# A change to a kernel

A Trainium2 kernel in raw Bass. Each change is traced through the code before it is run; then its result is given, and at the end why.

## The inputs

The reference program's inputs, by name, type and shape:

~~~text
x: float32 [128, 64, 128]
adj: float32 [64, 64]
L0_gnn_W1: float32 [128, 128]
L0_gnn_b1: float32 [128]
L0_gnn_W2: float32 [128, 128]
L0_gnn_b2: float32 [128]
L0_ffn_router_w: float32 [8, 128]
L0_ffn_w1: float32 [8, 341, 128]
L0_ffn_w2: float32 [8, 128, 341]
L0_ffn_w3: float32 [8, 341, 128]
L1_gnn_W1: float32 [256, 128]
L1_gnn_b1: float32 [256]
L1_gnn_g1: float32 [256]
L1_gnn_be1: float32 [256]
L1_gnn_W2: float32 [128, 256]
L1_gnn_b2: float32 [128]
L1_gnn_g2: float32 [128]
L1_gnn_be2: float32 [128]
L1_ffn_Wr: float32 [128, 8]
L1_ffn_W1s: float32 [128, 512]
L1_ffn_b1s: float32 [512]
L1_ffn_W2s: float32 [512, 128]
L1_ffn_b2s: float32 [128]
L1_ffn_W1p: float32 [8, 128, 512]
L1_ffn_b1p: float32 [8, 512]
L1_ffn_W2p: float32 [8, 512, 128]
L1_ffn_b2p: float32 [8, 128]
~~~

## The kernel

This version passes the check below. Parts that the changes do not touch are left out, as marked.

~~~python
import numpy as np
import concourse.bass as bass
from concourse import mybir
from contextlib import ExitStack
F32 = mybir.dt.float32
I32 = mybir.dt.int32
U32 = mybir.dt.uint32
ALU = mybir.AluOpType
ACT = mybir.ActivationFunctionType
AX = mybir.AxisListType
N = 64
P = 128
D = 128
STEPS = N - 2
HALF = N // 2
POINTS = (16, 28, 28)
MOST = max(POINTS)
PASSES = len(POINTS)
REFINE = 3
BIG = 1e15
ND, NP, NA = 12, 6, 5
LEVELS = 6
EARLY_SUMS = 108
SCALE_AT = 9
LATE_SUMS = 2 * N + 1 - EARLY_SUMS
C_ID = 0
C_ONE = C_ID + P
C_LOW = C_ONE + P
C_FLIP = C_LOW + N
C_PAIR = C_FLIP + N
C_GRID = C_PAIR + P
C_PT = C_GRID + POINTS[0]
C_DOWN = C_PT + MOST
C_J = C_DOWN + N
C_THR = C_J + 1
C_COLS = C_THR + N
def constants():
    c = np.zeros((P, C_COLS), np.float32)
    i = np.arange(P)
    c[:, C_ID:C_ID + P] = np.eye(P)
# ... lines 41 to 51 left out
    def __init__(self, eng, sem):
        self.eng, self.sem, self.n = eng, sem, 0
    def inc(self, ins):
        self.n += 1
        ins.then_inc(self.sem, 1)
        return self.n
    def chain(self, ins):
        self.eng.wait_ge(self.sem, self.inc(ins))
        return self.n
class Events:
    MADE = dict(
# ... lines 63 to 71 left out
    def __init__(self, S):
        self.sem = {name: S(f"eig_{engine}_event") for engine, names in self.MADE.items() for name in names}
        self.place = {name: i + 1 for names in self.MADE.values() for i, name in enumerate(names)}
    def on(self, name):
        return self.sem[name], 1
    def at(self, name):
        return self.sem[name], self.place[name]
def eig_memory(sb, wide):
    m = {}
    for name, shape in dict(
        A=[N, N], AT=[P, N], rowsum=[P, 4], dinv=[P, 4], dd=[P, N], L=[N, N], H=[N, N],
        Ah=[P, N], QT=[N, N], Q=[N, N], c=[N, 8], AI=[N, 2 * N],
        T=[N, N], QA=[N, N], B=[N, N], VR=[N, N], VRT=[N, N], hjunk=[N, N], SS=[N, N], VV=[N, N], YY=[N, N], F=[N, N],
        PA=[N, N], PAT=[N, N], PB=[N, N], PBT=[N, N], WA=[N, N], WB=[N, N], YTN=[N, N],
        TB=[P, N], EB=[P, N], NE2=[P, N], lim=[P, 8], xs=[P, MOST], RC=[P, MOST], cnt=[P, MOST], below=[N, P],
        JX=[P, MOST], SG=[P, 4 * MOST],
        TX1=[P, N], PV1=[P, N],
        PVC=[P, N], DM=[N, N], g=[N, N], g2=[N, N], onehot=[N, N], rf=[N, N], rb=[N, N], zf=[N, N], zb=[N, N],
        Z=[N, N], ZT=[N, N], sq=[N, N], zc=[N, 8],
        X=[N, N], XT=[N, N], R=[N, N], AX=[N, N], LD=[N, N], den=[N, N], num=[N, N], E0=[N, N], mask=[N, N], GR=[N, N], sq2=[N, N], den2=[N, N], inv=[N, N], NEB=[N, N], picks=[N, 2], chosen=[P, MOST],
        W=[N, N], sg=[N, 12], sc=[N, 24], UT2=[N, P],
    ).items():
        m[name] = sb("eg_" + name, shape)
    size = HALF * MOST
    m["picks"] = m["picks"].bitcast(U32)
# ... lines 97 to 102 left out
def at_step(k):
    trailing = N - 1 - k
    return trailing, trailing - 1
def tridiagonal_vector(nc, dve, S, E, C, m, ps):
    V, c, SS = nc.vector, m["c"], m["SS"]
    hd, hp, ha = S("hh_dve"), S("hh_pe"), S("hh_act")
    A = m["AI"][:, N:2 * N]
# ... lines 110 to 115 left out
        def done(n):
            dve.wait_ge(hd, k * ND + n)
# ... lines 118 to 150 left out
def tridiagonal_tensor(nc, pe, S, E, C, m, ps):
    T = nc.tensor
    hd, hp = S("hh_dve"), S("hh_pe")
    A = m["AI"][:, N:2 * N]
# ... lines 155 to 157 left out
        def from_column(out, rows, col, rhs):
            T.matmul(out, A[0:rows, col:col + 1].to_broadcast([rows, N]), rhs, start=True, stop=True).then_inc(hp, 1)
# ... lines 160 to 169 left out
def tridiagonal_scalar(nc, act, S, E, C, m, ps, t):
    F = nc.scalar
# ... lines 172 to 194 left out
def basis_tensor(nc, pe, S, E, C, m, ps):
    T = nc.tensor
# ... lines 197 to 233 left out
CHAIN = 2 + 4 * (HALF - 1)
def sect_at(p):
    return sum(CHAIN + (10 if n == 0 else 8 if n + 1 < PASSES else 6) for n in range(p))
def sections_vector(nc, dve, S, E, C, m, ps, t, rest):
    V = nc.vector
    TB, NE2, lim = m["TB"], m["NE2"], m["lim"]
    sect = S("sect_dve")
    for p, points in enumerate(POINTS):
        done = [sect_at(p)]
        TX, PV = m["TX"][p], m["PV"][p]
        xs, RC, JX, cnt = (m[n][:, 0:points] for n in ("xs", "RC", "JX", "cnt"))
        def link(ins):
            done[0] += 1
            ins.then_inc(sect, 1)
            dve.wait_ge(sect, done[0])
        places = C[:, C_PT:C_PT + points] if p else C[:, C_GRID:C_GRID + points]
        link(V.tensor_scalar(xs, places, lim[:, 4:5], lim[:, 3:4], ALU.mult, ALU.add))
        if p:
            dve.wait_ge(S("sect_sign"), p * HALF)
        link(V.tensor_tensor(TX, TB[:, 0:HALF].unsqueeze(2).to_broadcast([P, HALF, points]),
                             xs.unsqueeze(1).to_broadcast([P, HALF, points]), ALU.subtract))
        last = TX[:, 0, :]
        halves = (slice(0, points // 2), slice(points // 2, points))
        def step(ins):
            done[0] += 1
            ins.then_inc(sect, 1)
        for i in range(1, HALF):
# ... lines 261 to 269 left out
            if p == 1 and i == SCALE_AT:
                first_norm_scale(nc, dve, rest, S, E, t)
        dve.wait_ge(sect, done[0])
        link(V.reciprocal(RC[0:N, :], last[0:N, :]))
# ... lines 274 to 295 left out
def sections_scalar(nc, act, S, E, m, t):
    SG = m["SG"].rearrange("p (w q) -> p w q", w=4)
# ... lines 298 to 315 left out
def sections_tensor(nc, pe, S, E, C, m, ps):
    T = nc.tensor
    pair = C[:, C_PAIR:C_PAIR + P]
    SG = m["SG"].rearrange("p (w q) -> p w q", w=4)
# ... lines 320 to 334 left out
def eig_vector(nc, dve, S, E, C, m, ps, t, rest):
    UB, UTB, AHB = t["UB"], t["UTB"], t["AHB"]
    V = nc.vector
# ... lines 338 to 340 left out
    A, AT = m["A"], m["AT"]
# ... lines 342 to 386 left out
    SS, AI, F = m["SS"], m["AI"], m["F"]
# ... lines 388 to 417 left out
    ch(V.tensor_scalar(lim[:, 4:5], lim[:, 2:3], 2.0 / (N * POINTS[0] + 1), None, ALU.mult))
    sections_vector(nc, dve, S, E, C, m, ps, t, rest)
    TX, PV, RC = m["TX1"], m["PV1"], m["RC"]
    points = POINTS[-1]
# ... lines 422 to 425 left out
    a = own.inc(V.copy_predicated(m["PICK"], m["chosen"].unsqueeze(1).to_broadcast([P, HALF - 1, points]),
                                  m["PV"][-1][:, 1:HALF, :]))
    V.scalar_tensor_tensor(out=m["JX"][:, 0:points], in0=m["xs"][:, 0:points], scalar=1.0, in1=RC[:, 0:points], op0=ALU.mult,
                           op1=ALU.mult, accum_out=lim[:, 6:7]).then_inc(*E.on("lam_ready"))
    dve.wait_ge(own.sem, a)
# ... lines 431 to 440 left out
    DF, DM, NEB = m["PVC"][0:N, :], m["DM"], m["NEB"]
# ... lines 442 to 467 left out
    Z = m["Z"]
# ... lines 469 to 478 left out
    cuts, after = slice(15, 48, 16), slice(16, 49, 16)
# ... lines 480 to 569 left out
def eig_tensor(nc, pe, S, E, C, m, ps):
    T = nc.tensor
    ident, ones, flip = C[0:N, C_ID:C_ID + N], C[0:N, C_ONE:C_ONE + P], C[0:N, C_FLIP:C_FLIP + N]
    twice = C[0:N, C_PAIR:C_PAIR + P]
    def mm(out, lhsT, rhs):
        return T.matmul(out, lhsT, rhs, start=True, stop=True)
# ... lines 576 to 616 left out
    pe.wait_ge(*E.at(f"x_ready{REFINE}"))
    mm(ps[0][0:N, 0:N], m["X"][:, :], m["Q"][:, :]).then_inc(*E.on("w_ready"))
    pe.wait_ge(*E.at("ut_ready"))
    mm(ps[1][:, 0:N], m["UT2"][:, :], ident).then_inc(*E.on("blocks_ready"))
    mm(ps[2][:, 0:N], twice, m["UT2"][:, 0:N]).then_inc(*E.on("turned_blocks_ready"))
def eig_pool(nc, pool, S, m):
    pool.wait_ge(S("sect_dve"), sect_at(1))
    nc.gpsimd.memset(m["PICK"], 0.0).then_inc(S("sect_blank"), 1)
def eig_scalar(nc, act, S, E, C, m, ps, t):
    act.wait_ge(S("const_in"), 16)
    act.wait_ge(*E.at("deg_ready"))
    act.wait_ge(S("eig_dve"), 1)
    nc.scalar.activation(m["c"][:, 2:4], m["c"][:, 0:2], ACT.Sqrt).then_inc(*E.on("deg_root"))
    tridiagonal_scalar(nc, act, S, E, C, m, ps, t)
    basis_scalar(nc, act, S, E, m, ps)
    sections_scalar(nc, act, S, E, m, t)
    act.wait_ge(*E.at("znorm2"))
    nc.scalar.activation(m["zc"][:, 3:4], m["zc"][:, 2:3], ACT.Sqrt).then_inc(*E.on("znorm"))
    act.wait_ge(*E.at("turned_blocks_ready"))
    nc.scalar.copy(t["UTB"][0:N, 0:N], ps[2][0:N, 0:N]).then_inc(S("ut_half"), 1)
    nc.scalar.copy(t["UTB"][N:P, N:P], ps[2][N:P, 0:N]).then_inc(*E.on("ut_blocks"))
TILES = 16
PAIRS = 4
TOK = PAIRS * P
E8 = 8
HID0 = 341
CH0 = [(0, 128), (128, 128), (256, 85)]
CH1 = 4
EPS = 1e-5
GQ = 8
GROUPS = N // GQ
GT = GQ // PAIRS
TS = 256
TOKENS = TILES * TOK
NT = (2 * TOKENS + E8 * (TS - 1)) // TS
CAP = TOKENS + TS
ROW = P + 2
NOWHERE = 1 << 20
WB = (2 * HID0 + 3 * P, 2 * CH1 * P + CH1)
WST = (WB[0], WB[1] + P)
WSH = 2 * CH1 * P + CH1 + P
CHUNKS = (3, CH1)
BLOCKS = 10
SPLIT = (True, True)
PURE = -(-(TOKENS - E8 * (TS - 1)) // TS)
FIRSTS = (TOKENS + E8 * (TS - 1)) // TS
EARLY = 54
RING = 18
EACH = 8
ZERO = E8 * CAP * ROW // (P * BLOCKS)
K_TRI = 0
K_W8 = K_TRI + P
K_RESET = K_W8 + E8 * GQ
K_CARRY = K_RESET + 2 * E8 * GQ
K_BASE = K_CARRY + E8
K_IOTA = K_BASE + E8
K_J = K_IOTA + 32
K_J256 = K_J + 1
K_R2 = K_J256 + 1
K_OFF = K_R2 + 2
K_COLS = K_OFF + E8
def route_constants():
    c = np.zeros((P, K_COLS), np.float32)
    i = np.arange(P)
    c[:, K_TRI:K_TRI + P] = i[:, None] < i[None, :]
    c[:, K_W8:K_W8 + E8 * GQ] = np.repeat(E8 - np.arange(E8), GQ)
    c[:, K_RESET:K_RESET + 2 * E8 * GQ] = np.tile(np.arange(GQ) > 0, 2 * E8)
    c[0, K_CARRY:K_CARRY + E8] = CAP * np.arange(E8)
    c[:, K_BASE:K_BASE + E8] = CAP * np.arange(E8)
    c[:, K_IOTA:K_IOTA + 32] = TS * np.arange(32)
    c[:, K_J] = i
    c[:, K_J256] = TS * i
    c[:, K_R2] = 2 * i
    c[:, K_R2 + 1] = 2 * i + 1
    c[:, K_OFF:K_OFF + E8] = np.arange(E8)
    return c
SM = {}
def small_layout():
    at = 0
    for name, n in dict(w1g0=P, w2g0=P, b1g0=1, wr0=E8, wr1=E8, w1g1=2 * P, b1g1=2, w2g1=2 * P, b2g1=1, g1=2, be1=2,
                        g2=1, be2=1, b2row=TOK).items():
        SM[name] = (at, at + n)
        at += n
    return at
SMALL = small_layout()
def group(ap):
    return ap.rearrange("p (e q) -> p q e", e=E8)
def by_expert(ap):
    return ap.rearrange("p (e q) -> p e q", q=GQ)
def per_q(ap):
    return ap.unsqueeze(2).to_broadcast([P, GQ, E8])
ROUTED = dict(lg=TILES, lg_free=GROUPS, carried=GROUPS, rank=GROUPS, slots=2 * GROUPS, shift=GROUPS, gap=GROUPS, exp=2 * GROUPS,
              picked=GROUPS, gates=GROUPS, total=1, limits=1, limit_row=1, first=1)
SENT = [16 * N if split else 32 * N for split in SPLIT]
def due(s, lag):
    g, rest = divmod(s - lag, GT)
    return [g] if rest == 0 and 0 <= g < GROUPS else []
class Router:
    def __init__(self, nc, S, K, t, ps, layer):
        self.nc, self.S, self.K, self.t, self.layer = nc, S, K, t, layer
        self.split = SPLIT[layer]
        self.ways = 2 if self.split else 1
        self.lg, self.rank = ps[5][:, 0:E8 * GQ], ps[7][:, 0:self.ways * E8 * GQ]
        self.total, self.limit = ps[5][:, 256:256 + self.ways * E8], ps[5][:, 272:272 + NT]
    def s(self, name):
        return self.S(f"route_{name}")
    def past(self, name, n):
        return ROUTED[name] * self.layer + n
    def logits(self, pe, tile, xT):
        g = tile // GT
        if tile % GT == 0 and g >= 1:
            pe.wait_ge(self.s("lg_free"), self.past("lg_free", g))
        for q in range(PAIRS):
            at = (tile % GT) * PAIRS + q
            ins = self.nc.tensor.matmul(group(self.lg)[:, at, :], xT[:, q * P:(q + 1) * P],
                                        self.t[f"wr{self.layer}"], start=True, stop=True)
        ins.then_inc(self.s("lg"), 1)
# ... lines 734 to 767 left out
    def marks(self):
        r = self.t["rt"]
        return r["o"] if self.split else r["s"]
    def exp(self, act, g):
        s, c = self.s, self.t["rc"]
        if self.layer == 0:
            act.wait_ge(s("shift"), self.past("shift", g + 1))
            self.nc.scalar.activation(self.t["rt"]["x"], self.t["rt"]["x"], ACT.Exp).then_inc(s("exp"), 1)
        act.wait_ge(s("gap"), self.past("gap", g + 1))
        self.nc.scalar.activation(c["e2"], c["d"], ACT.Exp).then_inc(s("exp"), 1)
    def count(self, pe, g):
        T, r = self.nc.tensor, self.t["rt"]
        ones = self.t["ones"]
        pe.wait_ge(self.s("picked"), self.past("picked", g + 1))
        if g >= 1:
            pe.wait_ge(self.s("slots"), self.past("slots", 2 * g))
        T.matmul(self.rank, self.K[:, K_TRI:K_TRI + P], self.marks(), start=True, stop=False)
        T.matmul(self.rank, ones, r["e"][:, 0:self.ways * E8 * GQ], start=False, stop=True).then_inc(self.s("rank"), 1)
# ... lines 786 to 798 left out
    def gates(self, dve, own, g):
# ... lines 800 to 809 left out
        own.chain(V.reciprocal(c["m1"], c["mx"]))
        V.tensor_copy(self.t["pay"][:, qs, P + 1], c["m1"]).then_inc(own.sem, 1); own.n += 1
        own.chain(V.tensor_tensor(self.t["gate2"][:, qs], c["m1"], c["e2"], ALU.mult))
        V.nop().then_inc(s("gates"), 1)
    def scatter(self, pool, g, xs, ready):
        pool.wait_ge(self.s("slots"), self.past("slots", 2 * (g + 1)))
        pool.wait_ge(self.s("gates"), self.past("gates", g + 1))
        ready(g)
        for q in range(g * GQ, (g + 1) * GQ):
            self.send(q, 0, xs).then_inc(self.s("sent"), 16)
    def mark_second(self, pool):
        self.all_sent(pool)
        self.nc.gpsimd.iota(self.t["payi"][:, :, P], pattern=[[1, N]], base=TOKENS, channel_multiplier=N
                            ).then_inc(self.s("marked"), 1)
        self.nc.gpsimd.tensor_copy(self.t["pay"][:, :, P + 1], self.t["gate2"]).then_inc(self.s("marked"), 1)
        pool.wait_ge(self.s("marked"), 2 * (self.layer + 1))
    def send(self, q, k, xs):
        return self.nc.gpsimd.indirect_dma_start(
            out=xs, out_offset=bass.IndirectOffsetOnAxis(ap=self.t["slot"][:, k, q:q + 1], axis=0),
            in_=self.t["pay"][:, q, :], in_offset=None, bounds_check=E8 * CAP - 1, oob_is_err=False)
    def all_sent(self, eng):
        eng.wait_ge(self.s("sent"), sum(SENT[:self.layer + 1]))
    def table(self, dve, own):
        V, K, c, S, s = self.nc.vector, self.K, self.t["rc"], self.S, self.s
# ... lines 834 to 838 left out
        def by_part(ap):
            return ap.rearrange("p (k e) -> p k e", e=E8)
        def each_part(ap):
            return ap.unsqueeze(1).to_broadcast([P, parts, E8])
# ... lines 843 to 883 left out
    def real_rows(self, dve, own):
        V, K, s = self.nc.vector, self.K, self.s
        dve.wait_ge(s("limit_row"), self.past("limit_row", 1))
        for h in range(2):
            own.chain(V.tensor_scalar(self.t["real"][:, :, h], self.limit, K[:, K_R2 + h:K_R2 + h + 1],
                                      None, ALU.is_gt))
    def second_slots(self, own, ahead, base, step, look):
        V, second = self.nc.vector, self.t["second"]
        look = look.rearrange("p (q e) -> p q e", e=E8)
        own.inc(V.tensor_copy(step[:, 0:1], ahead[:, 0:1]))
        own.inc(V.tensor_tensor(step[:, 1:E8], ahead[:, 1:E8], ahead[:, 0:E8 - 1], ALU.subtract))
        own.chain(V.tensor_tensor(look, second.unsqueeze(2).to_broadcast([P, N, E8]),
                                  base.unsqueeze(1).to_broadcast([P, N, E8]), ALU.is_ge))
        own.chain(V.tensor_tensor(look, look, step.unsqueeze(1).to_broadcast([P, N, E8]), ALU.mult))
        own.chain(V.tensor_reduce(self.t["after"], look, AX.X, ALU.add))
        V.tensor_tensor(self.t["slot"][:, 1, :], second, self.t["after"], ALU.add).then_inc(self.s("second"), 1)
    def sum_counts(self, pe):
        s = self.s
        pe.wait_ge(s("carried"), self.past("carried", GROUPS))
        self.nc.tensor.matmul(self.total, self.t["ones"], self.t["carry"][:, GROUPS, :], start=True,
                              stop=True).then_inc(s("total"), 1)
    def spread_limits(self, pe):
        s = self.s
        pe.wait_ge(s("limits"), self.past("limits", 1))
        self.nc.tensor.matmul(self.limit, self.t["ones"], self.t["tb"]["diag"][:, 0:NT], start=True,
                              stop=True).then_inc(s("limit_row"), 1)
def pairs(ap):
    return ap.rearrange("p (q d) -> p q d", q=PAIRS)
def norm_sums(V, dve, own, t, x, eps_sem):
    for q in range(PAIRS):
        n = own.inc(V.bn_stats(t["bn"][:, q, :], x[:, q, :]))
    dve.wait_ge(own.sem, n)
    for q in range(PAIRS):
        n = own.inc(V.bn_aggr(t["mv"][:, q, :], t["bn"][:, q, :]))
    dve.wait_ge(own.sem, n)
    V.tensor_scalar(t["sd"][:, 0, :], t["mv"][:, :, 1], EPS, None, ALU.add).then_inc(eps_sem, 1)
# ... lines 920 to 938 left out
def first_norm_root(nc, act, S, E, t):
    A, l = nc.scalar, t["l1"]
    act.wait_ge(S("l1_sq"), N)
    A.activation(l["var"], l["sq"], ACT.Copy, scale=1.0 / D, bias=EPS).then_inc(*E.on("l1_var"))
    act.wait_ge(*E.at("l1_var"))
    A.activation(l["root"], l["var"], ACT.Sqrt).then_inc(*E.on("l1_root"))
def first_norm_scale(nc, dve, own, S, E, t):
    V, l = nc.vector, t["l1"]
    dve.wait_ge(*E.at("l1_root"))
    own.chain(V.reciprocal(l["inv"], l["root"]))
    V.tensor_tensor(l["off"], l["nm"], l["inv"], ALU.mult).then_inc(*E.on("l1_scale"))
def first_norm_apply(nc, act, S, E, t, q):
    l = t["l1"]
    if q == 0:
        act.wait_ge(*E.at("l1_scale"))
    nc.scalar.activation(t["mixed"][:, q, 0:P], t["X"][:, q, :], ACT.Identity, bias=l["off"][:, q:q + 1],
                         scale=l["inv"][:, q:q + 1]).then_inc(S("l1_done"), 1)
A0_STEPS = TILES + 5
def gnn0_pe(nc, pe, S, E, t, ps, route):
    T = nc.tensor
    for s in range(A0_STEPS):
        if s < TILES:
# ... lines 961 to 968 left out
            for q in range(PAIRS):
                ins = T.matmul(ps[0][:, q * P:(q + 1) * P], t["mixed"][:, s * PAIRS + q, 0:P], t["UB"], start=True, stop=True)
            ins.then_inc(S("a0_agg"), 1)
        for g in due(s, GT + 4):
            route.count(pe, g)
# ... lines 974 to 981 left out
        if 3 <= s < TILES + 3:
# ... lines 983 to 985 left out
            for q in range(PAIRS):
                ins = T.transpose(ps[4][:, q * P:(q + 1) * P], t["pay"][:, (s - 3) * PAIRS + q, 0:P], t["ident"])
            ins.then_inc(S("a0_t"), 1)
        if s < TILES:
# ... lines 990 to 1001 left out
def gnn0_act(nc, act, S, t, ps, route):
    A = nc.scalar
    act.wait_ge(S("small_in"), 16)
    for s in range(A0_STEPS):
# ... lines 1006 to 1008 left out
        if s < TILES:
            act.wait_ge(S("a0_agg"), s + 1)
            if s >= 2:
                act.wait_ge(S("a0_h"), s - 1)
# ... lines 1013 to 1023 left out
        if s < TILES:
            act.wait_ge(S("a0_h"), s + 1)
            if s >= 2:
                act.wait_ge(S("a0_o"), s - 1)
            A.activation(t["gh"][s % 2], ps[1][:, :], ACT.Relu, bias=t["b1g0"]).then_inc(S("a0_gh"), 1)
        for g in due(s, GT + 3):
            route.exp(act, g)
def gnn0_dve(nc, dve, own, S, t, ps, route):
    V, X = nc.vector, t["X"]
    dve.wait_ge(S("a0_rows"), 1)
    V.tensor_copy(t["rows"], ps[6][:, 0:1]).then_inc(S("a0_rows_out"), 1)
    dve.wait_ge(S("cleared"), 16 * BLOCKS)
    for s in range(A0_STEPS):
        if 2 <= s < TILES + 2:
            T = s - 2
            dve.wait_ge(S("a0_root"), T + 1)
            own.chain(V.reciprocal(t["sd"][:, 2, :], t["sd"][:, 1, :]))
            for q in range(PAIRS):
                ins = V.tensor_scalar(t["pay"][:, T * PAIRS + q, 0:P], X[:, T * PAIRS + q, :], t["mv"][:, q, 0:1],
                                      t["sd"][:, 2, q:q + 1], ALU.subtract, ALU.mult)
            ins.then_inc(S("a0_xh2"), 1)
        for g in due(s, GT + 3):
            route.choose(dve, own, g)
        for g in due(s, GT + 4):
            route.place(dve, own, g)
            route.gates(dve, own, g)
        if 1 <= s <= TILES:
            T = s - 1
            xt = X[:, T * PAIRS:(T + 1) * PAIRS, :]
            dve.wait_ge(S("a0_out"), s)
            dve.wait_ge(S("a0_pre"), s)
            if T >= 1:
                dve.wait_ge(S("a0_xh2"), T)
            V.tensor_tensor(xt, xt, pairs(ps[3][:, :]), ALU.add).then_inc(S("a0_xadd"), 1)
            dve.wait_ge(S("a0_xadd"), T + 1)
            norm_sums(V, dve, own, t, xt, S("a0_var"))
def clear_rows(nc, pool, S, zeros, xs):
    nc.gpsimd.memset(zeros, 0.0).then_inc(S("zeros"), 1)
    pool.wait_ge(S("zeros"), 1)
    pool.wait_ge(S("x_in"), 32)
    blocks = xs.rearrange("r c -> (r c)").rearrange("(n p x) -> n p x", p=P, x=ZERO)
    for n in range(BLOCKS):
        pool.dma_start(blocks[n], zeros).then_inc(S("cleared"), 16)
    pool.wait_ge(S("cleared"), 16 * BLOCKS)
def mark_first(nc, pool, S, t, layer):
    nc.gpsimd.iota(t["payi"][:, :, P], pattern=[[1, N]], base=0, channel_multiplier=N).then_inc(S("ids"), 1)
    pool.wait_ge(S("ids"), layer + 1)
def gnn0_pool(nc, pool, S, t, route, xs):
    mark_first(nc, pool, S, t, 0)
    pool.wait_ge(S("a0_rows_out"), 1)
    pool.wait_ge(S("small_in"), 16)
    nc.gpsimd.tensor_scalar(t["b2mixed"], t["b2row"], t["rows"], None, ALU.mult).then_inc(S("a0_b2"), 1)
    pool.wait_ge(S("a0_b2"), 1)
    pool.wait_ge(S("l1_done"), N)
    for T in range(TILES):
        xt = t["X"][:, T * PAIRS:(T + 1) * PAIRS, :]
        nc.gpsimd.tensor_tensor(xt, xt, pairs(t["b2mixed"]), ALU.add).then_inc(S("a0_pre"), 1)
    def ready(g):
        pool.wait_ge(S("a0_xh2"), GT * (g + 1))
    for g in range(GROUPS):
        route.scatter(pool, g, xs, ready)
def uses(slot, ways):
    return len(range(slot, NT, ways))
FIRST_LAYER = dict(w=NT, t=NT, xt=NT, goal=NT, ys=NT, freed=NT - 3, up=3 * NT, hs=3 * NT, hh=3 * NT,
                   down=NT)
FIRST_LAYER.update({f"xin{i}": 16 * uses(i, 4) for i in range(4)})
FIRST_LAYER.update({f"back{i}": 32 * uses(i, 3) for i in range(3)})
def experts_sp(nc, sp, S, t, route, xs, planes):
    layer = route.layer
    s = lambda n: S(f"tile_{n}")
    past = lambda name, n: FIRST_LAYER[name] * layer + n
    route.all_sent(sp)
    sp.wait_ge(S("route_first"), layer + 1)
    for j in range(NT):
        if route.split and j == PURE:
            sp.wait_ge(S("route_sent_second"), 16 * N * sum(SPLIT[:layer + 1]))
        at = sp.value_load(t["first"][j:j + 1, 0:1], min_val=0, max_val=E8 * CAP - TS)
        if j >= 4:
            sp.wait_ge(s("t"), past("t", j - 3))
            sp.wait_ge(s("goal"), past("goal", j - 3))
            sp.wait_ge(s("ys"), past("ys", j - 3))
        sp.dma_start(t["xin"][j % 4], xs[bass.ds(at, TS), :].rearrange("(p h) c -> p (h c)", h=2)
                     ).then_inc(s(f"xin{j % 4}"), 16)
        if EARLY <= j < EARLY + TILES:
            fetch_early(sp, S, t, planes, layer, j - EARLY)
def experts_pool(nc, pool, S, t, route, xs, planes):
    layer = route.layer
    s = lambda n: S(f"tile_{n}")
    past = lambda name, n: FIRST_LAYER[name] * layer + n
    def give_back(j):
        pool.wait_ge(s("goal"), past("goal", j + 1))
        if j >= 3:
            pool.wait_ge(s(f"back{j % 3}"), past(f"back{j % 3}", 32 * (j // 3)))
            pool.nop().then_inc(s("freed"), 1)
        pool.wait_ge(s("ys"), past("ys", j + 1))
        for h in range(2):
            nc.gpsimd.indirect_dma_start(
                out=planes, out_offset=bass.IndirectOffsetOnAxis(ap=t["goal"][:, j * 2 + h:j * 2 + h + 1], axis=0),
                in_=t["ysb"][j % RING][:, h, :], in_offset=None, bounds_check=2 * TOKENS - 1, oob_is_err=False,
            ).then_inc(s(f"back{j % 3}"), 16)
    j = 0
    if route.split:
        pool.wait_ge(S("route_second"), sum(SPLIT[:layer + 1]))
        route.mark_second(pool)
        for q in range(N):
            route.send(q, 1, xs).then_inc(S("route_sent_second"), 16)
            if q % EACH == EACH - 1:
                give_back(j)
                j += 1
    for j in range(j, NT):
        give_back(j)
def experts_dve(nc, dve, own, S, t, ps, route):
# ... lines 1136 to 1138 left out
    V, W = nc.vector, t["W"]
    def weights(j):
        expert = dve.value_load(t["expert"][j:j + 1, 0:1], min_val=0, max_val=E8 - 1)
        if j >= 2:
            dve.wait_ge(s("down"), past("down", j - 1))
        if layer == 1:
            if j >= 2:
                dve.wait_ge(s("biased"), j - 1)
            V.tensor_copy(t["wst"][j % 2][:, WB[1]:WST[1]], t["b2p"][:, bass.ds(expert * P, P)]).then_inc(s("b2"), 1)
        V.tensor_copy(t["wst"][j % 2][:, 0:WB[layer]], W[:, bass.ds(expert * WB[layer], WB[layer])]).then_inc(s("w"), 1)
    def turned(j):
        dve.wait_ge(s(f"xin{j % 4}"), past(f"xin{j % 4}", 16 * (j // 4 + 1)))
        V.copy_predicated(t["goal"][:, 2 * j:2 * j + 2], t["real"][:, j, :],
                          t["xini"][j % 4].rearrange("p (h c) -> p h c", h=2)[:, :, P]).then_inc(s("goal"), 1)
        dve.wait_ge(s("t"), past("t", j + 1))
        if j >= 2:
            dve.wait_ge(s("down"), past("down", j - 1))
        V.tensor_copy(t["xte"][j % 2], ps[6][:, 0:TS]).then_inc(s("xt"), 1)
# ... lines 1157 to 1198 left out
def experts_act(nc, act, S, t, ps, layer):
    s = lambda n: S(f"tile_{n}")
    past = lambda name, n: FIRST_LAYER[name] * layer + n
    A = nc.scalar
    n_c = CHUNKS[layer]
    for j in range(NT):
        for c in range(n_c):
            n = n_c * j + c
            act.wait_ge(s("up"), past("up", n + 1))
            if layer == 0:
                w = CH0[c][1]
                if j >= 1:
                    act.wait_ge(s("hh"), past("hh", n - 2))
                A.activation(t["hs"][c][0:w, :], ps[c][0:w, 0:TS], ACT.Silu).then_inc(s("hs"), 1)
            else:
                if j >= 1:
                    act.wait_ge(s("down"), past("down", j))
                A.activation(t["hh"][c], ps[c][:, 0:TS], ACT.Gelu,
                             bias=t["wst"][j % 2][:, 2 * CH1 * P + c:2 * CH1 * P + c + 1]).then_inc(s("hh"), 1)
def experts_pe(nc, pe, S, t, ps, layer):
    s = lambda n: S(f"tile_{n}")
    past = lambda name, n: FIRST_LAYER[name] * layer + n
    T = nc.tensor
    n_c = CHUNKS[layer]
    def turn_in(j):
        pe.wait_ge(s(f"xin{j % 4}"), past(f"xin{j % 4}", 16 * (j // 4 + 1)))
        if j >= 1:
            pe.wait_ge(s("xt"), past("xt", j))
        for h in range(2):
            ins = T.transpose(ps[6][:, h * P:(h + 1) * P], t["xin"][j % 4][:, h * ROW:h * ROW + P], t["ident"])
        ins.then_inc(s("t"), 1)
    def up(j, c):
# ... lines 1231 to 1242 left out
    def down(j, c):
        n = CH0[c][1] if layer == 0 else P
        at = 2 * HID0 if layer == 0 else CH1 * P
        pe.wait_ge(s("hh"), past("hh", n_c * j + c + 1))
        if c == 0 and j >= 2:
            pe.wait_ge(s("ys"), past("ys", j - 1))
        for h in range(2):
            ins = T.matmul(ps[4 + j % 2][:, h * P:(h + 1) * P], t["hh"][c][0:n, h * P:(h + 1) * P],
                           t["wst"][j % 2][0:n, at + c * P:at + (c + 1) * P], start=(c == 0 and h == 0),
                           stop=(c == n_c - 1 and h == 1))
        if c == n_c - 1:
            ins.then_inc(s("down"), 1)
# ... lines 1255 to 1265 left out
def plane(planes, k, T):
    return planes.rearrange("(k p q) c -> k p q c", k=2, p=P)[k][:, T * PAIRS:(T + 1) * PAIRS, :]
def fetch_early(sp, S, t, planes, layer, T):
    if T == 0:
        sp.wait_ge(S("tile_freed"), FIRST_LAYER["freed"] * layer + FIRSTS)
    if T >= 4:
        sp.wait_ge(S("early_add"), TILES * layer + T - 3)
    sp.dma_start(t["yb"][T], plane(planes, 0, T)).then_inc(S(f"early{T % 4}"), 16)
def fetch_second(sp, S, t, planes, layer):
    sp.wait_ge(S("early_add"), TILES * (layer + 1))
    for w in range(3):
        sp.wait_ge(S(f"tile_back{w}"), 32 * uses(w, 3) * (layer + 1))
    for T in range(TILES):
        if T >= 8:
            sp.wait_ge(S("late_add"), TILES * layer + T - 7)
        sp.dma_start(t["yb"][T], plane(planes, 1, T)).then_inc(S(f"late{T % 8}"), 16)
def add_plane(V, dve, S, t, layer, T, name, lanes):
    xt = t["X"][:, T * PAIRS:(T + 1) * PAIRS, :]
    dve.wait_ge(S(f"{name}{T % lanes}"), 16 * (TILES // lanes * layer + T // lanes + 1))
    V.tensor_tensor(xt, xt, t["yb"][T], ALU.add).then_inc(S(f"{name}_add"), 1)
MIX_STEPS = TILES + 4
def mix_dve(nc, dve, own, S, t):
    V = nc.vector
    for s in range(MIX_STEPS):
# ... lines 1290 to 1292 left out
        if s >= 4:
            T = s - 4
# ... lines 1295 to 1306 left out
def mix_act(nc, act, S, t, ps):
    A = nc.scalar
    for s in range(MIX_STEPS):
# ... lines 1310 to 1312 left out
        if 2 <= s <= TILES + 1:
            T = s - 2
# ... lines 1315 to 1318 left out
        if 1 <= s <= TILES:
            T = s - 1
# ... lines 1321 to 1328 left out
        if 3 <= s <= TILES + 2:
            T = s - 3
# ... lines 1331 to 1334 left out
def mix_pe(nc, pe, S, t, ps):
    T = nc.tensor
# ... lines 1337 to 1352 left out
def batch_norm_dve(nc, dve, own, S, t, n, chunks, stats, gamma, beta, out):
    V = nc.vector
    dve.wait_ge(S(f"bn{n}_stats"), chunks * TILES)
    for c in range(chunks):
        own.chain(V.bn_aggr(t["bmv"][:, c, :], stats[:, c, :]))
    V.tensor_scalar(t["bsd"][:, 0:chunks], t["bmv"][:, 0:chunks, 1], EPS, None, ALU.add).then_inc(S(f"bn{n}_var"), 1)
    dve.wait_ge(S(f"bn{n}_root"), 1)
    own.chain(V.reciprocal(t["bsd"][:, 4:4 + chunks], t["bsd"][:, 2:2 + chunks]))
    own.chain(V.tensor_tensor(out[:, 0, :], t["bsd"][:, 4:4 + chunks], gamma, ALU.mult))
    own.chain(V.tensor_tensor(t["bsd"][:, 6:6 + chunks], t["bmv"][:, 0:chunks, 0], out[:, 0, :], ALU.mult))
    V.tensor_tensor(out[:, 1, :], beta, t["bsd"][:, 6:6 + chunks], ALU.subtract).then_inc(S(f"bn{n}_ready"), 1)
def batch_norm_act(nc, act, S, t, n, chunks):
    act.wait_ge(S(f"bn{n}_var"), 1)
    nc.scalar.activation(t["bsd"][:, 2:2 + chunks], t["bsd"][:, 0:chunks], ACT.Sqrt).then_inc(S(f"bn{n}_root"), 1)
def out_act(nc, act, S, t):
    act.wait_ge(S("bn1_ready"), 1)
    for T in range(TILES):
        if T >= 3:
            act.wait_ge(S("o_mm"), T - 2)
        for c in range(2):
            ins = nc.scalar.activation(t["hid"][T % 3][:, c, :], t["HP"][:, c, T * TOK:(T + 1) * TOK], ACT.Relu,
                                       bias=t["bn1"][:, 1, c:c + 1], scale=t["bn1"][:, 0, c:c + 1])
        ins.then_inc(S("o_hid"), 1)
def out_pe(nc, pe, S, t, ps):
    for T in range(TILES):
        pe.wait_ge(S("o_hid"), T + 1)
        if T >= 3:
            pe.wait_ge(S("o_out"), T - 2)
        for c in range(2):
            ins = nc.tensor.matmul(ps[T % 3][:, :], t["w2g1"][:, c * P:(c + 1) * P], t["hid"][T % 3][:, c, :],
                                   start=(c == 0), stop=(c == 1))
        ins.then_inc(S("o_mm"), 1)
def out_dve(nc, dve, S, t, ps):
    V = nc.vector
    for T in range(TILES):
        tk = slice(T * TOK, (T + 1) * TOK)
        dve.wait_ge(S("o_mm"), T + 1)
        V.tensor_scalar(t["OUT1"][:, tk], ps[T % 3][:, :], t["b2g1"], None, ALU.add).then_inc(S("o_out"), 1)
        dve.wait_ge(S("o_out"), T + 1)
        V.bn_stats(t["bno"][:, 0, T * 6:(T + 1) * 6], t["OUT1"][:, tk]).then_inc(S("bn2_stats"), 1)
A1_STEPS = TILES + 7
LAG = 6
RATE = 6
UNITS = 2 * CH1 * TILES
A1_STEPS = 3 + -(-UNITS // RATE)
PLACED = TILES + 3
def units(s):
    return range(max(0, RATE * (s - 3)), min(UNITS, max(0, RATE * (s - 2))))
def unit(n):
    i, k = divmod(n, 2 * CH1)
    return i, k, k in (0, 1, 3, 5), (0, 1, 0, 2, 1, 3, 2, 3)[k]
def gnn1_pe(nc, pe, S, t, ps, route):
    T = nc.tensor
    def up(i, c):
        n = CH1 * i + c
        if c == 0:
            pe.wait_ge(S("a1_xT"), i + 1)
        if n >= 2:
            pe.wait_ge(S("a1_hh"), n - 1)
        T.matmul(ps[2 + c % 2][:, :], t["WS"][:, c * P:(c + 1) * P], t["x1"][i], start=True,
                 stop=True).then_inc(S("a1_up"), 1)
    def down(i, c):
        pe.wait_ge(S("a1_hh"), CH1 * i + c + 1)
        if c == 0 and i >= 2:
            pe.wait_ge(S("a1_xsh"), i - 1)
        for q in range(PAIRS):
            ins = T.matmul(ps[4 + 2 * (i % 2)][:, q * P:(q + 1) * P], t["sh"][c][:, q * P:(q + 1) * P],
                           t["WS"][:, (CH1 + c) * P:(CH1 + c + 1) * P], start=(c == 0 and q == 0),
                           stop=(c == CH1 - 1 and q == PAIRS - 1))
        if c == CH1 - 1:
            ins.then_inc(S("a1_down"), 1)
    def shared(n):
        i, k, rising, c = unit(n)
        if rising:
            up(i, c)
        else:
            down(i, c)
    pe.wait_ge(S("w1_in"), 32)
    for s in range(A1_STEPS):
# ... lines 1432 to 1447 left out
        if 2 <= s < TILES + 2:
# ... lines 1449 to 1452 left out
            for q in range(PAIRS):
                ins = T.transpose(ps[1][:, q * P:(q + 1) * P], t["pay"][:, i * PAIRS + q, 0:P], t["ident"])
            ins.then_inc(S("a1_t2"), 1)
        for n in todo[2:4]:
# ... lines 1457 to 1462 left out
def gnn1_act(nc, act, S, t, ps, route):
    A = nc.scalar
    def gelu(n):
        i, k, rising, c = unit(n)
        if not rising:
            return
        n = CH1 * i + c
        act.wait_ge(S("a1_up"), n + 1)
        if i >= 1:
            act.wait_ge(S("a1_down"), i)
        A.activation(t["sh"][c], ps[2 + c % 2][:, :], ACT.Gelu,
                     bias=t["WS"][:, 2 * CH1 * P + c:2 * CH1 * P + c + 1]).then_inc(S("a1_hh"), 1)
# ... lines 1475 to 1491 left out
def gnn1_dve(nc, dve, own, S, t, ps, route):
    V, X = nc.vector, t["X"]
    def affine(T):
        if T >= 2:
            dve.wait_ge(S("a1_t1"), T - 1)
        V.tensor_scalar(t["mgm"][T % 2], t["OUT1"][:, T * TOK:(T + 1) * TOK], t["bn2"][:, 0, 0:1], t["bn2"][:, 1, 0:1],
                        ALU.mult, ALU.add).then_inc(S("a1_gm"), 1)
    def add_shared(i):
        xt = X[:, i * PAIRS:(i + 1) * PAIRS, :]
        dve.wait_ge(S("a1_xh"), i + 1)
        dve.wait_ge(S("a1_down"), i + 1)
        V.tensor_tensor(xt, xt, pairs(ps[4 + 2 * (i % 2)][:, :]), ALU.add).then_inc(S("a1_xsh"), 1)
    dve.wait_ge(S("bn2_ready"), 1)
    affine(0)
    for s in range(A1_STEPS):
        if s + 1 < TILES:
            affine(s + 1)
        if 1 <= s <= TILES:
            T = s - 1
            dve.wait_ge(S("a1_root"), s)
            own.chain(V.reciprocal(t["sd"][:, 2, :], t["sd"][:, 1, :]))
            for q in range(PAIRS):
                ins = V.tensor_scalar(t["pay"][:, T * PAIRS + q, 0:P], X[:, T * PAIRS + q, :], t["mv"][:, q, 0:1],
                                      t["sd"][:, 2, q:q + 1], ALU.subtract, ALU.mult)
            ins.then_inc(S("a1_xh"), 1)
# ... lines 1517 to 1544 left out
    for n in units(A1_STEPS - 1):
        i, k, rising, c = unit(n)
        if k == 2 * CH1 - 1:
            add_shared(i)
def gnn1_pool(nc, pool, S, t, route, xs):
    pool.wait_ge(S("bn2_ready"), 1)
    mark_first(nc, pool, S, t, 1)
    def ready(g):
        pool.wait_ge(S("a1_xh"), GT * (g + 1))
    for g in range(GROUPS):
        route.scatter(pool, g, xs, ready)
def last_dve(nc, dve, S, t):
    V = nc.vector
    for T in range(TILES):
        dve.wait_ge(S("early_add"), TILES + T + 1)
        add_plane(V, dve, S, t, 1, T, "late", 8)
def last_store(pool, S, t, out):
    for T in range(TILES):
        qs = slice(T * PAIRS, (T + 1) * PAIRS)
        pool.wait_ge(S("late_add"), TILES + T + 1)
        pool.dma_start(out[:, qs, :], t["X"][:, qs, :]).then_inc(S("stored"), 16)
    pool.wait_ge(S("stored"), 16 * TILES)
def build(nc, d, out, scratch):
    with ExitStack() as ctx:
        def sb(name, shape):
            return ctx.enter_context(nc.sbuf_tensor(name, shape, F32))
        sems = {}
        def S(name):
            if name not in sems:
                sems[name] = ctx.enter_context(nc.semaphore(name))
            return sems[name]
        xs, planes = scratch
        ps = [ctx.enter_context(nc.psum_tensor(f"bank{i}", [P, 512], F32)) for i in range(8)]
        C = sb("consts", [P, C_COLS])
        K = sb("kroute", [P, K_COLS])
        small = sb("small", [P, SMALL])
        X = sb("X", [P, N, D])
        U1 = sb("u1", [P, TOKENS])
        PAY = sb("pay", [P, 2 * N * ROW])
        W = sb("wreg", [P, E8 * WB[1] + WSH])
        assert E8 * WB[0] <= E8 * WB[1] + WSH
        work = sb("work", [P, 10 * TOK])
        t = dict(X=X, W=W, ident=C[:, C_ID:C_ID + P], ones=C[:, C_ONE:C_ONE + P])
        for name, (a, b) in SM.items():
            t[name] = small[:, a:b]
        for name in ("UB", "UTB", "AHB"):
            t[name] = sb(name, [P, P])[:, :]
        t["pay"], t["mixed"] = [PAY[:, k * N * ROW:(k + 1) * N * ROW].rearrange("p (q r) -> p q r", r=ROW) for k in range(2)]
        t["payi"] = PAY[:, :].bitcast(I32)[:, 0:N * ROW].rearrange("p (q r) -> p q r", r=ROW)
        t["HP"] = PAY[:, 0:2 * TOKENS].rearrange("p (c t) -> p c t", c=2)
        t["OUT1"] = U1[:, :]
        t["yb"] = [pairs(U1[:, T * TOK:(T + 1) * TOK]) for T in range(TILES)]
        t["WS"] = W[:, E8 * WB[1]:E8 * WB[1] + WSH]
        r = sb("rt", [P, 11 * E8 * GQ])
        t["rt"] = {n: r[:, k * E8 * GQ:(k + 1) * E8 * GQ] for k, n in enumerate(("a", "b", "x", "s", "lg", "o1", "o2"))}
        t["rt"].update({n: r[:, k * E8 * GQ:(k + 2) * E8 * GQ] for n, k in (("o", 5), ("i", 7), ("e", 9))})
        r = sb("rc", [P, 6 * GQ])
        t["rc"] = {n: r[:, k * GQ:(k + 1) * GQ] for k, n in enumerate(("m1", "m2", "mx", "d", "e2", "z"))}
        ways = [2 if split else 1 for split in SPLIT]
        carry = sb("carry", [P, sum(ways) * (GROUPS + 1) * E8])
        slot = ctx.enter_context(nc.sbuf_tensor("slot", [P, 2, 2, N], I32))
        ints = ctx.enter_context(nc.sbuf_tensor("ints", [P, 2, 2], I32))
        goal = ctx.enter_context(nc.sbuf_tensor("goal", [P, 2, 2 * NT], I32))
        real = ctx.enter_context(nc.sbuf_tensor("real", [P, 2, 2 * NT], U32))
        r = sb("tb", [P, 8 * 3 * E8 + P + 1])
        t["tb"] = {n: r[:, k * 3 * E8:(k + 1) * 3 * E8] for k, n in enumerate(("n", "k", "end", "start", "u", "m", "e", "f"))}
        t["tb"]["diag"] = r[:, 24 * E8:24 * E8 + P]
        t["tb"]["v"] = r[:, 24 * E8 + P:24 * E8 + P + 1]
        t["bn"], t["mv"], t["sd"] = sb("bn", [P, PAIRS, 6]), sb("mv", [P, PAIRS, 2]), sb("sd", [P, 3, PAIRS])
        nm = sb("norm", [P, 2, 2, PAIRS])
        t["norm"] = [nm[:, w, :, :] for w in range(2)]
        t["bnh"], t["bno"] = sb("bnh", [P, 2, TILES * 6]), sb("bno", [P, 1, TILES * 6])
        t["bmv"], t["bsd"], t["bn1"], t["bn2"] = sb("bmv", [P, 2, 2]), sb("bsd", [P, 8]), sb("bn1", [P, 2, 2]), sb("bn2", [P, 2, 1])
        at = [0]
        def room(region, n):
            at[0] += n
            return region[:, at[0] - n:at[0]]
        def take(n):
            return room(work, n)
        at[0] = N * ROW
        t["wst"] = [room(PAY, WST[1]) for _ in range(2)]
        xin = [room(PAY, 2 * ROW) for _ in range(4)]
        t["xin"], t["xini"] = xin, [a.bitcast(I32) for a in xin]
        for name, n in dict(xte=2, hh=4, hs=3).items():
            t[name] = [room(PAY, TS) for _ in range(n)]
        t["ysb"] = [work[:, k * TS:(k + 1) * TS].rearrange("p (h c) -> p h c", h=2) for k in range(RING)]
        t["yt"] = [room(PAY, TS).rearrange("p (h c) -> p h c", h=2) for _ in range(2)]
        t["b2p"] = room(PAY, E8 * P)
        at[0] = 0
        t["mxh"] = [pairs(take(TOK)) for _ in range(2)]
# ... lines 1635 to 1650 left out
        def piece(name, shape):
            w = shape[1]
            spot[0] += w
            return U1[0:shape[0], spot[0] - w:spot[0]]
        m = eig_memory(piece, work)
        assert spot[0] <= 13 * TOK, spot
        def layer_view(layer):
            v = dict(t)
            lo, w = sum(ways[:layer]), ways[layer]
            v["carry"] = carry[:, lo * (GROUPS + 1) * E8:(lo + w) * (GROUPS + 1) * E8].rearrange("p (g e) -> p g e", e=w * E8)
            v["slot"] = slot[:, layer, :, :]
            v["first"], v["expert"] = ints[:, layer, 0:1], ints[:, layer, 1:2]
            v["goal"] = goal[:, layer, :]
            v["real"] = real[:, layer, :].rearrange("p (j h) -> p j h", h=2)
            return v
        views = [layer_view(0), layer_view(1)]
        routes = [Router(nc, S, K, views[k], ps, k) for k in range(2)]
        E = Events(S)
        block = ctx.enter_context(nc.Block())
        @block.sync
        def _(sp):
            sp.dma_start(C[:, :], d["consts"]).then_inc(S("const_in"), 16)
            sp.dma_start(m["A"], d["adj"]).then_inc(S("adj_in"), 16)
            sp.dma_start(m["AT"][0:N, :], d["adjT"]).then_inc(S("adj_in"), 16)
            sp.dma_start(m["AT"][N:P, :], d["adjT"]).then_inc(S("adj_in"), 16)
            for h in range(2):
                sp.dma_start(X[h * N:(h + 1) * N, :, :],
                             d["x"].rearrange("(p two) n d -> two n p d", two=2)[h]).then_inc(S("x_in"), 16)
            sp.dma_start(small[:, :], d["small"]).then_inc(S("small_in"), 16)
            sp.dma_start(K[:, :], d["kroute"]).then_inc(S("kroute_in"), 16)
            sp.dma_start(W[:, 0:E8 * WB[0]], d["w0"]).then_inc(S("w0_in"), 16)
            experts_sp(nc, sp, S, views[0], routes[0], xs, planes[0])
            fetch_second(sp, S, t, planes[0], 0)
            sp.wait_ge(S("tile_w"), NT)
            sp.dma_start(W[:, 0:E8 * WB[1]], d["w1"]).then_inc(S("w1_in"), 16)
            sp.dma_start(t["WS"], d["ws"]).then_inc(S("w1_in"), 16)
            sp.wait_ge(S("o_hid"), TILES)
            sp.dma_start(t["b2p"], d["b2p"]).then_inc(S("b2p_in"), 16)
            experts_sp(nc, sp, S, views[1], routes[1], xs, planes[1])
            fetch_second(sp, S, t, planes[1], 1)
        @block.tensor
        def _(pe):
            eig_tensor(nc, pe, S, E, C, m, ps)
            pe.wait_ge(S("kroute_in"), 16)
            gnn0_pe(nc, pe, S, E, t, ps, routes[0])
            routes[0].sum_counts(pe)
            routes[0].spread_limits(pe)
            experts_pe(nc, pe, S, views[0], ps, 0)
            mix_pe(nc, pe, S, t, ps)
            out_pe(nc, pe, S, t, ps)
            gnn1_pe(nc, pe, S, t, ps, routes[1])
            experts_pe(nc, pe, S, views[1], ps, 1)
        @block.vector
        def _(dve):
            own = Count(dve, S("dve_own"))
            eig_vector(nc, dve, S, E, C, m, ps, t, own)
            dve.wait_ge(S("small_in"), 16)
            dve.wait_ge(S("kroute_in"), 16)
            for layer in range(2):
                w = 2 if SPLIT[layer] else 1
                own.chain(nc.vector.tensor_copy(views[layer]["carry"][:, 0, :].rearrange("p (k e) -> p k e", e=E8),
                                                K[:, K_CARRY:K_CARRY + E8].unsqueeze(1).to_broadcast([P, w, E8])))
            gnn0_dve(nc, dve, own, S, t, ps, routes[0])
            routes[0].table(dve, own)
            routes[0].real_rows(dve, own)
            experts_dve(nc, dve, own, S, views[0], ps, routes[0])
            mix_dve(nc, dve, own, S, t)
            batch_norm_dve(nc, dve, own, S, t, 1, 2, t["bnh"], t["g1"], t["be1"], t["bn1"])
            out_dve(nc, dve, S, t, ps)
            batch_norm_dve(nc, dve, own, S, t, 2, 1, t["bno"], t["g2"], t["be2"], t["bn2"])
            gnn1_dve(nc, dve, own, S, t, ps, routes[1])
            experts_dve(nc, dve, own, S, views[1], ps, routes[1])
            last_dve(nc, dve, S, t)
        @block.scalar
        def _(act):
            eig_scalar(nc, act, S, E, C, m, ps, t)
            gnn0_act(nc, act, S, t, ps, routes[0])
            experts_act(nc, act, S, views[0], ps, 0)
            mix_act(nc, act, S, t, ps)
            batch_norm_act(nc, act, S, t, 1, 2)
            out_act(nc, act, S, t)
            batch_norm_act(nc, act, S, t, 2, 1)
            gnn1_act(nc, act, S, t, ps, routes[1])
            experts_act(nc, act, S, views[1], ps, 1)
        @block.gpsimd
        def _(pool):
            clear_rows(nc, pool, S, PAY[:, 0:ZERO], xs)
            eig_pool(nc, pool, S, m)
            gnn0_pool(nc, pool, S, t, routes[0], xs)
            experts_pool(nc, pool, S, views[0], routes[0], xs, planes[0])
            pool.wait_ge(S("early_add"), TILES)
            for T in range(TILES):
                add_plane(nc.gpsimd, pool, S, t, 0, T, "late", 8)
            gnn1_pool(nc, pool, S, t, routes[1], xs)
            experts_pool(nc, pool, S, views[1], routes[1], xs, planes[1])
            last_store(pool, S, t, out)
def kernel(x, adj, L0_gnn_W1, L0_gnn_b1, L0_gnn_W2, L0_gnn_b2, L0_ffn_router_w, L0_ffn_w1, L0_ffn_w2, L0_ffn_w3,
           L1_gnn_W1, L1_gnn_b1, L1_gnn_g1, L1_gnn_be1, L1_gnn_W2, L1_gnn_b2, L1_gnn_g2, L1_gnn_be2,
           L1_ffn_Wr, L1_ffn_W1s, L1_ffn_b1s, L1_ffn_W2s, L1_ffn_b2s, L1_ffn_W1p, L1_ffn_b1p, L1_ffn_W2p, L1_ffn_b2p):
    import concourse.bacc as bacc
    from concourse.bass_utils import run_bass_kernel_spmd
    A = np.asarray
    def column(a, n=1):
        return A(a).reshape(n, P).T
    def rows(a):
        a = A(a)
        return a.reshape(-1, P, a.shape[-1]).transpose(1, 0, 2).reshape(P, -1)
    small = dict(
        w1g0=A(L0_gnn_W1), w2g0=A(L0_gnn_W2), b1g0=column(L0_gnn_b1), wr0=A(L0_ffn_router_w).T, wr1=A(L1_ffn_Wr),
        w1g1=A(L1_gnn_W1).T, b1g1=column(L1_gnn_b1, 2), w2g1=rows(A(L1_gnn_W2).T), b2g1=column(L1_gnn_b2),
        g1=column(L1_gnn_g1, 2), be1=column(L1_gnn_be1, 2), g2=column(L1_gnn_g2), be2=column(L1_gnn_be2),
        b2row=np.tile(A(L0_gnn_b2).reshape(1, P), (P, PAIRS)),
    )
    w0 = np.zeros((P, E8, WB[0]), np.float32)
    w0[:, :, 0:HID0] = A(L0_ffn_w1).transpose(2, 0, 1)
    w0[:, :, HID0:2 * HID0] = A(L0_ffn_w3).transpose(2, 0, 1)
    for c, (a, w) in enumerate(CH0):
        w0[0:w, :, 2 * HID0 + c * P:2 * HID0 + (c + 1) * P] = A(L0_ffn_w2)[:, :, a:a + w].transpose(2, 0, 1)
    w1 = np.zeros((P, E8, WB[1]), np.float32)
    w1[:, :, 0:CH1 * P] = A(L1_ffn_W1p).transpose(1, 0, 2)
    w1[:, :, CH1 * P:2 * CH1 * P] = A(L1_ffn_W2p).reshape(E8, CH1, P, P).transpose(2, 0, 1, 3).reshape(P, E8, CH1 * P)
    w1[:, :, 2 * CH1 * P:2 * CH1 * P + CH1] = A(L1_ffn_b1p).reshape(E8, CH1, P).transpose(2, 0, 1)
    ws = np.concatenate([A(L1_ffn_W1s), rows(L1_ffn_W2s), column(L1_ffn_b1s, CH1),
# ... lines 1774 to 1781 left out
    d = {k[3:]: nc.dram_tensor(k, v.shape, F32, kind="ExternalInput").ap() for k, v in arrays.items()}
    out = nc.dram_tensor("out", (N, P, D), F32, kind="ExternalOutput").ap()
    xs = nc.dram_tensor("rows", (E8 * CAP, ROW), F32).ap()
    planes = [nc.dram_tensor(f"planes{n}", (2 * TOKENS, D), F32).ap() for n in range(2)]
    build(nc, d, out.rearrange("q r d -> r q d"), (xs, planes))
    r = run_bass_kernel_spmd(nc, [arrays], core_ids=[0])
    return r.results[0]["out"].reshape(2 * N, N, D)
~~~

## The check

Each version is built for the chip and then run in the instruction-level simulator with its race detector on. The run must end, and the outputs must be finite and agree with the reference within bounds. A version can fail by a data race, a semaphore race, a deadlock, NaN or inf, wrong values, a read of memory that it has not written, or a refusal by the build. The simulator fills memory that was never written with NaN and refuses most reads of bytes that still belong to an earlier tile.

## Change 1, to the kernel above

~~~diff
--- before.py
+++ after.py
@@ -650,13 +650,13 @@
 TOKENS = TILES * TOK
 NT = (2 * TOKENS + E8 * (TS - 1)) // TS
 CAP = TOKENS + TS
-ROW = P + 2
+ROW = P + 16
 NOWHERE = 1 << 20
 WB = (2 * HID0 + 3 * P, 2 * CH1 * P + CH1)
 WST = (WB[0], WB[1] + P)
 WSH = 2 * CH1 * P + CH1 + P
 CHUNKS = (3, CH1)
-BLOCKS = 10
+BLOCKS = 11
 SPLIT = (True, True)
 PURE = -(-(TOKENS - E8 * (TS - 1)) // TS)
 FIRSTS = (TOKENS + E8 * (TS - 1)) // TS
@@ -664,6 +664,7 @@
 RING = 18
 EACH = 8
 ZERO = E8 * CAP * ROW // (P * BLOCKS)
+PAY_COLS = 16640
 K_TRI = 0
 K_W8 = K_TRI + P
 K_RESET = K_W8 + E8 * GQ
@@ -1057,9 +1058,10 @@
             V.tensor_tensor(xt, xt, pairs(ps[3][:, :]), ALU.add).then_inc(S("a0_xadd"), 1)
             dve.wait_ge(S("a0_xadd"), T + 1)
             norm_sums(V, dve, own, t, xt, S("a0_var"))
-def clear_rows(nc, pool, S, zeros, xs):
+def clear_rows(nc, pool, S, zeros, rest, xs):
     nc.gpsimd.memset(zeros, 0.0).then_inc(S("zeros"), 1)
-    pool.wait_ge(S("zeros"), 1)
+    nc.gpsimd.memset(rest, 0.0).then_inc(S("zeros"), 1)
+    pool.wait_ge(S("zeros"), 2)
     pool.wait_ge(S("x_in"), 32)
     blocks = xs.rearrange("r c -> (r c)").rearrange("(n p x) -> n p x", p=P, x=ZERO)
     for n in range(BLOCKS):
@@ -1069,7 +1071,6 @@
     nc.gpsimd.iota(t["payi"][:, :, P], pattern=[[1, N]], base=0, channel_multiplier=N).then_inc(S("ids"), 1)
     pool.wait_ge(S("ids"), layer + 1)
 def gnn0_pool(nc, pool, S, t, route, xs):
-    mark_first(nc, pool, S, t, 0)
     pool.wait_ge(S("a0_rows_out"), 1)
     pool.wait_ge(S("small_in"), 16)
     nc.gpsimd.tensor_scalar(t["b2mixed"], t["b2row"], t["rows"], None, ALU.mult).then_inc(S("a0_b2"), 1)
@@ -1078,6 +1079,8 @@
     for T in range(TILES):
         xt = t["X"][:, T * PAIRS:(T + 1) * PAIRS, :]
         nc.gpsimd.tensor_tensor(xt, xt, pairs(t["b2mixed"]), ALU.add).then_inc(S("a0_pre"), 1)
+    pool.wait_ge(S("a0_agg"), 2)
+    mark_first(nc, pool, S, t, 0)
     def ready(g):
         pool.wait_ge(S("a0_xh2"), GT * (g + 1))
     for g in range(GROUPS):
@@ -1580,7 +1583,7 @@
         small = sb("small", [P, SMALL])
         X = sb("X", [P, N, D])
         U1 = sb("u1", [P, TOKENS])
-        PAY = sb("pay", [P, 2 * N * ROW])
+        PAY = sb("pay", [P, PAY_COLS])
         W = sb("wreg", [P, E8 * WB[1] + WSH])
         assert E8 * WB[0] <= E8 * WB[1] + WSH
         work = sb("work", [P, 10 * TOK])
@@ -1589,7 +1592,8 @@
             t[name] = small[:, a:b]
         for name in ("UB", "UTB", "AHB"):
             t[name] = sb(name, [P, P])[:, :]
-        t["pay"], t["mixed"] = [PAY[:, k * N * ROW:(k + 1) * N * ROW].rearrange("p (q r) -> p q r", r=ROW) for k in range(2)]
+        t["pay"] = PAY[:, 0:N * ROW].rearrange("p (q r) -> p q r", r=ROW)
+        t["mixed"] = PAY[:, PAY_COLS - N * P:PAY_COLS].rearrange("p (q r) -> p q r", r=P)
         t["payi"] = PAY[:, :].bitcast(I32)[:, 0:N * ROW].rearrange("p (q r) -> p q r", r=ROW)
         t["HP"] = PAY[:, 0:2 * TOKENS].rearrange("p (c t) -> p c t", c=2)
         t["OUT1"] = U1[:, :]
@@ -1734,7 +1738,7 @@
             experts_act(nc, act, S, views[1], ps, 1)
         @block.gpsimd
         def _(pool):
-            clear_rows(nc, pool, S, PAY[:, 0:ZERO], xs)
+            clear_rows(nc, pool, S, PAY[:, 0:ZERO], PAY[:, ZERO:PAY_COLS - N * P], xs)
             eig_pool(nc, pool, S, m)
             gnn0_pool(nc, pool, S, t, routes[0], xs)
             experts_pool(nc, pool, S, views[0], routes[0], xs, planes[0])
~~~

### Trace

1. The diff in order.
 - `ROW` goes from 130 to 144, which changes `pay`, `xs`, `xin` and the `room` start.
 - `BLOCKS` goes from 10 to 11, which changes `ZERO` and the counts of `cleared`.
 - `PAY_COLS = 16640` is new.
 - `clear_rows` gains a second memset over `rest`, and `zeros` is awaited at 2.
 - `mark_first` for layer 0 moves from the head of `gnn0_pool` to after the `a0_pre` loop, behind `pool.wait_ge(S("a0_agg"), 2)`.
 - `PAY` is sized by `PAY_COLS`.
 - `t["pay"]` is columns 0 to 64·144 = 9216, and `t["mixed"]` is columns 8448 to 16640 with pitch 128.
 - The call passes `PAY[:, 6912:8448]` as `rest`.

2. Sizes. Before, 2·64·130 = 16640, so `PAY` does not grow. `xs` has 8·8448 = 67584 rows, and 67584·144 = 9732096 words. Divided by 128·11 = 1408, this is exactly 6912 = `ZERO`, so the rearrange into `(n p x)` leaves no remainder and all of `xs` is cleared. Both `cleared` waits shown, in `clear_rows` and `gnn0_dve`, are written `16 * BLOCKS` = 176, which 11 DMAs deliver.

3. Do the expert buffers that follow `at[0] = N * ROW` still fit? From 9216:
 - two `wst` of 1156 end at 11528;
 - four `xin` of 288 end at 12680;
 - nine buffers of 256 (`xte`, `hh`, `hs`) end at 14984;
 - two `yt` end at 15496;
 - `b2p` of 1024 ends at 16520.

 That is below 16640, with 120 columns spare. `wst` starts where `pay` ends, so `send(q, 1, xs)` during the experts reads no expert buffer.

4. `pay` and `mixed` now share columns 8448 to 9216. In `mixed` these are q = 0..5, which are tile 0 and half of tile 1. In `pay` they are part of row 58 (8352 to 8496) through row 63, in tiles 14 and 15. Can a `pay` write reach a `mixed` row before the PE has read it?
 - The iota writes column 128 of every row; row 58 gives 8480, inside `mixed` q = 0, and row 63 gives 9200, inside q = 5.
 - The aggregation loop reads `t["mixed"][:, s * PAIRS + q, 0:P]`, with `ins.then_inc(S("a0_agg"), 1)` on the last matmul of each s.
 - Value 2 therefore stands for s = 0 and s = 1, which cover q = 0..7. The Trainium skill states that matmuls start and complete in program order, so the increment on the last one covers the earlier reads.
 - Tile 2 begins at 8448 + 8·128 = 9472, beyond 9216.

 The moved iota is safe against the PE reads. The ACT writes of `mixed` are covered by `pool.wait_ge(S("l1_done"), N)`.

5. The DVE also writes the shared columns: at s = 16 it normalises tile 14 into rows 56..59, and at s = 17 tile 15. By then it has passed `dve.wait_ge(S("a0_out"), s)` for earlier steps, up to 15 before the s = 16 write. The PE raises those after the `a0_agg` matmuls of steps 0 and 1 in its stream. The exact `a0_out` line is left out, but ACT's printed wait on `a0_agg` feeds the same tile pipeline. The gate column of rows 56..63 is written later, with the last group. No early writer remains.

6. Does the moved block leave a read of column P without its writer? The printed readers are the `send` DMAs, later on the pool queue, after `pool.wait_ge(S("ids"), layer + 1)`. The PE transposes only `0:P`. DVE writes to `0:P` and P + 1 may run beside the iota, but they are other bytes: offsets 0..127 and 129 against 128 in each 144-word row.

7. Can `a0_agg` = 2 depend on something the pool does afterwards? The pool has already raised `a0_rows_out`'s dependents and all 16 `a0_pre` before this wait. PE step 1 precedes `route.count`, which is due first at s = 6 (GT = 2, lag 6). ACT's wait on `a0_h` for step s ≥ 2 is PE work. Scatter increments `sent`, whose waiters printed are the expert stage and `mark_second`. No cycle appears; gnn0_pe's waits at the left-out lines cannot be inspected.

8. `send` transfers `t["pay"][:, q, :]`, now with padding 130..143. Who writes those bytes first? Columns 0..6911 come from the first memset, 6912..8447 from the second, and 8448..9215 from `first_norm_apply`, which stores 128 full columns per q. Every byte is written and finite. For layer 1, `HP` covers 0..16384 and is filled by the mix stage (its lines are partly left out), so the padding then holds hidden activations. The padding lands in `xin` and is not consumed: `turn_in` reads `h * ROW:h * ROW + P`, and `copy_predicated` takes column P.

9. The two memsets write disjoint columns and both raise `zeros` on one engine. The awaited 2 is the full total, so no partial count can satisfy it. `rest` ends at 8448 exactly where `mixed` begins, so early ACT stores do not meet it. DVE stores to `pay` follow `cleared`, which follows `zeros` = 2.

10. The shifted expert buffers meet `HP` at other tiles than before. Is a mix write to `HP` ordered after the last layer-0 use? `fetch_second` waits for all `tile_back`, which follow all `ys` and `goal`, hence the experts' work on these buffers; the layer-0 final X needs `late_add` after that. `b2p` at 15496..16520 loads after `o_hid` = 16, when all `HP` reads are done; its tail beyond 16384 was last `mixed`, read long before.

11. Shapes: `xs[...].rearrange("(p h) c -> p (h c)")` gives 288 columns, matching each `xin`. `payi` keeps pitch 144. Row indices and `bounds_check` count rows and are unaffected. The memset and iota remain SBUF operands on GpSimd. Left-out lines of `first_norm_sum` may use `mixed`; 128-wide access fits the new pitch, and any wider use cannot be judged.

12. Weighing: no printed fault stands. The riskiest access is the layer-0 iota into columns shared with `mixed`; it is closed by `pool.wait_ge(S("a0_agg"), 2)`, exactly the two tiles that overlap. The padding reads are closed by the second memset and the `mixed` stores. The forecast is a pass, with the residual risk in left-out lines.

Verdict before the run: it passes the check (chance of passing: 88 in 100).

### Result

The version passed the check.

## Why change 1 passed

A near version read memory that it had not written, or went out of bounds:

~~~text
RuntimeError: Attempt to read data for sbuf tensor pay (id: 11) accessed memory that's partially uninitialized
~~~

From that version to this one:

~~~diff
--- before.py
+++ after.py
@@ -1059,7 +1059,8 @@
             dve.wait_ge(S("a0_xadd"), T + 1)
             norm_sums(V, dve, own, t, xt, S("a0_var"))
-def clear_rows(nc, pool, S, zeros, xs):
+def clear_rows(nc, pool, S, zeros, rest, xs):
     nc.gpsimd.memset(zeros, 0.0).then_inc(S("zeros"), 1)
-    pool.wait_ge(S("zeros"), 1)
+    nc.gpsimd.memset(rest, 0.0).then_inc(S("zeros"), 1)
+    pool.wait_ge(S("zeros"), 2)
     pool.wait_ge(S("x_in"), 32)
     blocks = xs.rearrange("r c -> (r c)").rearrange("(n p x) -> n p x", p=P, x=ZERO)
@@ -1738,5 +1739,5 @@
         @block.gpsimd
         def _(pool):
-            clear_rows(nc, pool, S, PAY[:, 0:ZERO], xs)
+            clear_rows(nc, pool, S, PAY[:, 0:ZERO], PAY[:, ZERO:PAY_COLS - N * P], xs)
             eig_pool(nc, pool, S, m)
             gnn0_pool(nc, pool, S, t, routes[0], xs)
~~~

The easiest break was the padding. With `ROW = P + 16`, each `send` reads `in_=self.t["pay"][:, q, :]`, 144 words a row, while iota, normalisation and gate lines write only offsets 0..129. The first memset covers columns 0..6911, exactly rows 0..47 (48·144 = 6912). The slice `PAY[:, ZERO:PAY_COLS - N * P]` covers 6912..8447, and `first_norm_apply` stores the rest, 8448..9215, as 128-wide `mixed` rows. So every padding word has a writer before the first `send`.

Without the second memset, rows 48..57 keep padding words never written: row 48 has 7042..7055 and row 57 has 8338..8351. Row 58's padding starts at 8482, already inside `mixed`. The message names `pay` as partially uninitialized; the reader is not named, but likely it is the layer-0 `send` of row 48. The two hunks add that memset, its argument and the wait for 2.

The deciding rule is the checker's: a DMA may not read SBUF memory never written, and a transfer counts padding that nobody uses. In the kernel before the change, `ROW = P + 2` left no padding. For the moved iota, the overlap of `pay` with `mixed` is closed separately by `pool.wait_ge(S("a0_agg"), 2)`.

The trace in hindsight. The forecast was right. Step 8 decided it: it listed a writer for each range of the padding, and the near version, which lacks only the memset over 6912..8447, bears out that range by failing; its message names `pay` but no columns. The recount agrees: 9732096 / 1408 = 6912, expert buffers end at 16520 of 16640, and tiles 0 and 1 are the ones that share columns with `pay`. Step 5's order for the DVE stores rested partly on the left-out `a0_out` line, step 7 on left-out waits in `gnn0_pe`, step 10 on left-out mix lines, and step 11 on unseen use in `first_norm_sum`; the pass settles these doubts for the checker only. A chip run is not run.

To carry over. When a row pitch grows and whole rows are still transferred, list a writer for each padding word up to the last row, since the old clear may stop short of it. When two views then overlap, count which tiles share columns and match the wait to them.
